# A change to a kernel

A Trainium2 kernel in raw Bass. Each change is traced through the code before it is run; then its result is given, and at the end why.

## The inputs

The reference program's inputs, by name, type and shape:

~~~text
x: float32 [6250, 256]
src: int32 [100000]
dst: int32 [100000]
edge_type_16: int32 [100000]
L0_gnn_relvectors: float32 [16, 256]
L0_gnn_w_ih: float32 [768, 256]
L0_gnn_w_hh: float32 [768, 256]
L0_gnn_b_ih: float32 [768]
L0_gnn_b_hh: float32 [768]
L0_ffn_sW1: float32 [256, 256]
L0_ffn_sb1: float32 [256]
L0_ffn_sW2: float32 [256, 128]
L0_ffn_sb2: float32 [128]
L0_ffn_sW3: float32 [128, 256]
L0_ffn_sb3: float32 [256]
L0_ffn_eW1: float32 [4, 256, 128]
L0_ffn_eb1: float32 [4, 128]
L0_ffn_eW2: float32 [4, 128, 64]
L0_ffn_eb2: float32 [4, 64]
L0_ffn_eW3: float32 [4, 64, 256]
L0_ffn_eb3: float32 [4, 256]
L0_ffn_gW: float32 [256, 4]
L0_ffn_gb: float32 [4]
L1_gnn_W: float32 [256, 256]
L1_gnn_b: float32 [256]
L1_ffn_Wr: float32 [256, 8]
L1_ffn_br: float32 [8]
L1_ffn_ln_g: float32 [8, 256]
L1_ffn_ln_b: float32 [8, 256]
L1_ffn_W1: float32 [8, 256, 1024]
L1_ffn_b1: float32 [8, 1024]
L1_ffn_W2: float32 [8, 1024, 256]
L1_ffn_b2: float32 [8, 256]
~~~

## The kernel

This version passes the check below. Parts that the changes do not touch are left out, as marked.

~~~python
from contextlib import ExitStack
import concourse.bass as bass
from concourse import mybir
F32 = mybir.dt.float32
BF16 = mybir.dt.bfloat16
FR = mybir.dt.float32r
I32 = mybir.dt.int32
ALU = mybir.AluOpType
ACT = mybir.ActivationFunctionType
AX = mybir.AxisListType.X
ds = bass.ds
P = 128
N = 6250
D = 256
C = D // P
NE = 100000
RELS = 16
NT = (N + P - 1) // P
NPAD = NT * P
GW = 4
GROUPS = NT // GW
W = GW * P
EP, EJ = 112, 7
CHUNKS = EP * EJ
# ... lines 25 to 31 stand in the diff
H = 1024
HC = H // P
E0 = 4
E1 = 8
TT = 256
# ... lines 37 to 39 left out
ECOLS = CAP // P
LCOLS = E1 * ECOLS + SUB
TURN_CREDIT = 3
# ... lines 43 to 49 stand in the diff
        def sem(name):
            return ctx.enter_context(nc.semaphore(name))
# ... lines 52 to 57 stand in the diff
        results = nc.dram_tensor("results", (2 * NPAD + TT, D), F32).ap()
        x_res = sb("x_res", [P, NT * D], F32)
        ident = sb("ident", [P, P], F32)
        ustrict = sb("ustrict", [P, P], F32)
        ones = sb("ones", [P, P], F32)
        eps = sb("eps", [P, 1], F32)
        zeros = sb("zeros", [P, D], F32)
# ... lines 65 to 70 left out
        ts_idx = sb("ts_idx", [P, GW, E1], F32)
        def x_cols(first, count):
            return x_res[:, ds(first * D, count * D)]
# ... lines 74 to 82 stand in the diff
        zlhs = zeros[:, 0:P // 2].bitcast(BF16)
        zrhs = zeros[:, 0:2 * D // 2].bitcast(BF16)
        ln_mean = sb("ln_mean", [P, NT], F32, graph)
# ... lines 86 to 91 left out
        def settled(eng):
            eng.sem_inc(waits_passed, 1)
        def halves(w):
            return [(half, 2 * half, min(2, w - 2 * half)) for half in range((w + 1) // 2)]
        class Chain:
            def __init__(self, eng, name, per):
                self.eng, self.sem, self.per = eng, sem(name), per
            def begin(self, round_):
                base = round_ * self.per
                self.base, self.n = base if isinstance(base, int) else self.eng.snap(base), 0
            def link(self, instruction):
                self.n += 1
                instruction.then_inc(self.sem, 1)
                self.eng.wait_ge(self.sem, self.base + self.n)
            def end(self):
                assert self.n <= self.per, self.n
                if self.n < self.per:
                    self.eng.sem_inc(self.sem, self.per - self.n)
# ... lines 110 to 137 left out
        setup = ctx.enter_context(ExitStack())
        weights = {}
        Wr = sb("Wr", [P, C, E1], F32, graph)
# ... lines 141 to 151 stand in the diff
        rest = sb("rest", [P, 2, 2, D], F32, layer0)
        def wt(name, shape):
            weights[name] = sb(name, shape, F32, layer0)
# ... lines 155 to 182 left out
        kmb = sb("kmb", [P, EJ], F32, setup)
        ov = sb("ov", [P, NT, EJ], F32, setup)
        ov2 = sb("ov2", [P, NT, EJ], F32, setup)
# ... lines 186 to 192 stand in the diff
                 (sb("stats_b", [P, GW, 6], F32, setup), sb("mean_var_b", [P, GW, 2], F32, setup),
                  sb("stdev_b", [P, GW], F32, setup), sb("rstd_b", [P, GW], F32, setup),
                  sb("h4_b", [P, GW, D], F32, setup), sb("part_b", [P, GW, PARTS * D], BF16, setup),
# ... lines 196 to 208 left out
        edges_turned = sem("edges_turned")
        edges_copied = sem("edges_copied")
        lohi_ready = sem("lohi_ready")
# ... lines 212 to 217 stand in the diff
        iotas = sem("iotas")
        s_var = sem("s_var")
        s_std = sem("s_std")
# ... lines 221 to 229 left out
        with nc.Block() as block:
            @block.sync
            def _(sp):
                sp.wait_ge(edges_clear, 1)
                full = NE // (EJ * P)
                left = NE - full * EJ * P
                for n, name in enumerate(("dst", "src", "edge_type_16")):
                    e = a[name]
                    sp.dma_start(edge_i[n][0:full, :],
                                 e[0:full * EJ * P].rearrange("(p c) -> p c", p=full)).then_inc(edges_loaded, 16)
                    sp.dma_start(edge_i[n][full:full + 1, 0:left],
                                 e[full * EJ * P:NE].rearrange("(p c) -> p c", p=1)).then_inc(edges_loaded, 16)
                sp.dma_start(x_res[:, 0:(NT - 1) * D].rearrange("p (t d) -> p t d", d=D),
                             a["x"][0:(NT - 1) * P, :].rearrange("(t p) d -> p t d", p=P)).then_inc(x_loaded, 16)
# ... lines 244 to 249 stand in the diff
                    sp.dma_start(table1[ds(g * W, w * P), :].rearrange("(t p) d -> p t d", p=P),
                                 part_[:, 0:w, :]).then_inc(s_out, 16)
# ... lines 252 to 257 stand in the diff
                nc.gpsimd.iota(iw[1][:, :], pattern=[[P, NT]], base=0, channel_multiplier=0).then_inc(iotas, 1)
# ... lines 259 to 264 stand in the diff
                nc.gpsimd.memset(zeros[:, :], 0.0).then_inc(consts_ready, 1)
                nc.gpsimd.memset(eps[:, :], EPS).then_inc(consts_ready, 1)
                pool.wait_ge(consts_ready, 4)
                nc.gpsimd.affine_select(out=ident[:, :], in_=ident[:, :], compare_op=ALU.not_equal, fill=1.0,
                                        base=0, pattern=[[-1, P]], channel_multiplier=1).then_inc(consts_ready, 1)
                nc.gpsimd.affine_select(out=ustrict[:, :], in_=ones[:, :], compare_op=ALU.is_gt, fill=0.0,
                                        base=0, pattern=[[1, P]], channel_multiplier=-1).then_inc(consts_ready, 1)
            @block.scalar
            def _(act):
                n = 0
                def load(dst, src):
                    nonlocal n
                    n += 1
                    act.dma_start(dst, src, allow_slow_non_contiguous=True).then_inc(loads_done, 16)
# ... lines 279 to 303 left out
                def stages(g, w, buffers):
                    _, mean_var_, stdev_, _, h4_, part_, rest_ = buffers
# ... lines 306 to 328 left out
                act.sem_inc(s_mid, TURN_CREDIT)
                act.sem_inc(s_lo, TURN_CREDIT)
                table1_groups(act, stages)
# ... lines 332 to 347 stand in the diff
                nc.vector.tensor_copy(ts_idx[:, :, :], iw[4][:, :].rearrange("p (t j) -> p t j", j=E1))
                nc.vector.tensor_scalar(kmb[:, :], iw[3][:, :], BIG, None, ALU.subtract)
                chain.link(nc.vector.tensor_scalar(kidx[:, :], iw[3][:, :], 1.0, None, ALU.add))
                dve.wait_ge(edges_loaded, 6 * 16)
                for n in range(3):
                    nc.vector.tensor_copy(edge_f[n][0:EP, :], edge_i[n][0:EP, :]).then_inc(edges_float, 1)
# ... lines 354 to 360 left out
                top = bmm[0:EP, 0, :].unsqueeze(1).to_broadcast([EP, NT, EJ])
                low = bmm[0:EP, 1, :].unsqueeze(1).to_broadcast([EP, NT, EJ])
# ... lines 363 to 368 left out
                nc.vector.tensor_reduce(lohi[0:EP, 0, :], ov2[0:EP], AX, ALU.min)
                chain.link(nc.vector.tensor_tensor(ov[0:EP], ov[0:EP], kp, ALU.mult))
# ... lines 371 to 377 stand in the diff
                        nc.vector.tensor_copy(
                            view[:, j0:j0 + k, :],
                            bank[2 * n + half][:, 0:k * EP].rearrange("p (j k) -> p j k", k=EP)).then_inc(edges_copied, 1)
# ... lines 381 to 404 stand in the diff
                turned = 0
                for dst, blocks in ((wihT, 6), (whhT, 6)):
                    for c in range(C):
                        for j0 in range(0, blocks, 4):
# ... lines 409 to 412 left out
                            nc.vector.tensor_tensor(dst[1][:, c, o], bank[(turned - 1) % 6][:, 0:k * P],
                                                    dst[0][:, c, o].bitcast(F32), ALU.subtract).then_inc(raw_copied, 1)
# ... lines 415 to 424 left out
                def stages(g, w, buffers):
# ... lines 426 to 436 left out
                    def first_rest():
                        dve.wait_ge(s_h, g + 1)
                        for half, lo, k in halves(w):
                            dve.wait_ge(s_hi, 2 * g + half + 1)
                            dve.wait_ge(s_lo, TURN_CREDIT + 2 * g - 2)
                            nc.vector.tensor_tensor(rest_[:, half, 0:k, :], h4_[:, lo:lo + k, :],
                                                    part_[:, lo:lo + k, 0:D], ALU.subtract).then_inc(s_r1, 1)
                    def second_rest():
                        for half, lo, k in halves(w):
                            dve.wait_ge(s_mid, TURN_CREDIT + 2 * g + half + 1)
                            nc.vector.tensor_tensor(rest_[:, half, 0:k, :], rest_[:, half, 0:k, :],
                                                    part_[:, lo:lo + k, D:2 * D], ALU.subtract).then_inc(s_r2, 1)
# ... lines 449 to 451 left out
            def _(pe):
# ... lines 453 to 462 left out
                pe.wait_ge(lohi_ready, 1)
                for n in range(2):
                    last = nc.tensor.transpose(bank[6][0:NT, n * EP:(n + 1) * EP], lohi[0:EP, n, :],
# ... lines 466 to 474 stand in the diff
                turned = 0
                for n, blocks in enumerate((6, 6, 2)):
# ... lines 477 to 485 left out
                            turned += 1
        setup.close()
# ... lines 488 to 561 stand in the diff
                    onehot[:, ds(slot, U), :], iota_row[:, :].unsqueeze(1).to_broadcast([P, U, P]), base,
                    dstT[:, ds(k, U)].unsqueeze(2).to_broadcast([P, U, P]), ALU.add, ALU.is_equal)
                if q.with_types:
                    last = nc.vector.tensor_tensor(
                        typehot[:, ds(slot, U), :], iota_row[:, 0:RELS].unsqueeze(1).to_broadcast([P, U, RELS]),
                        typeT[:, ds(k, U)].unsqueeze(2).to_broadcast([P, U, RELS]), ALU.is_equal)
                last.then_inc(q.hot, 1)
# ... lines 569 to 588 stand in the diff
                                     start=False, stop=False, skip_group_check=True)
                    last = nc.tensor.matmul(low[:, 0:D], hot, ring_rows[:, ds(row0 + (s * PARTS + 2) * D, D)],
                                            start=False, stop=False, skip_group_check=True)
                    if q.with_types:
                        last = nc.tensor.matmul(low[:, D:width], hot, types[:, ds(type0 + s * RELS, RELS)],
                                                start=False, stop=False, skip_group_check=True)
                last.then_inc(q.used, 1)
            nc.tensor.matmul(wide[:, 0:2 * D], zlhs, zrhs[:, 0:2 * D], start=False, stop=True, skip_group_check=True)
            nc.tensor.matmul(low[:, 0:width], zlhs, zrhs[:, 0:width], start=False, stop=True,
                             skip_group_check=True).then_inc(q.done, 1)
# ... lines 599 to 616 left out
        def router_choice(f, chain, w, experts):
            def wide(v):
# ... lines 619 to 643 left out
        q1 = Gather("g1", table1, True)
# ... lines 645 to 648 left out
        S = {n: sem("d_" + n) for n in names}
# ... lines 650 to 715 left out
        def pe_d3(pe, g, w):
# ... lines 717 to 719 left out
            for i in range(w):
# ... lines 721 to 724 left out
                last = nc.tensor.matmul(bank[2][:, o], ones[0:1, :], gb[:, :], start=False, stop=True,
                                        skip_group_check=True)
# ... lines 727 to 747 left out
        def pe_d4(pe, g, w):
# ... lines 749 to 758 left out
            for half, lo, k in halves(w):
                for i in range(lo, lo + k):
                    acc = bank[3 + half][:, (i - lo) * D:(i - lo + 1) * D]
                    nc.tensor.matmul(acc, a2T[:, 0, i * P:(i + 1) * P], sW3[:, :], start=i == lo, stop=False,
                                     skip_group_check=True)
# ... lines 764 to 903 left out
        def dve_d3(dve, chain, g, w):
# ... lines 905 to 915 left out
            wide = [v.unsqueeze(2).to_broadcast([P, w, E0]) for v in (w1, w2)]
# ... lines 917 to 948 left out
        def evacuate1(dve, g, i):
# ... lines 950 to 952 left out
            wide, low = BANKS1[i] if not (isinstance(t, int) and t == 0) else BANKS1[GW - 1]
# ... lines 954 to 987 left out
                evacuate(dve, g, i)
            return gather
# ... lines 990 to 999 stand in the diff
                pe.sem_inc(S["h2T_ps"], CREDIT)
                run_graph(lambda g, i: pe_windows(pe, q1, g, i, BANKS1),
                          [lambda g, w, f=f: f(pe, g, w) for f in (pe_d1, pe_d2, pe_d3, pe_d4, pe_d5)], pe)
            @block.scalar
# ... lines 1004 to 1010 stand in the diff
            @block.vector
            def _(dve):
                chain = Chain(dve, "layer0_chain", 64)
                sum_chain[0] = Chain(dve, "g1_sum_chain", 2)
                dve.sem_inc(S["r1_done"], CREDIT)
# ... lines 1016 to 1024 stand in the diff
        W2 = sb("W2", [P, HC, D], F32, ffn)
        W1_high, W1_low = ([sb(f"W1_{n}0", [P, C, H], FR, ffn)] for n in ("high", "low"))
# ... lines 1027 to 1033 left out
        X = {n: sem("x_" + n) for n in names}
# ... lines 1035 to 1046 left out
        def load_expert(eng, b, e):
            raw, small = expert_loads(b, e)
            for loads, name in ((raw, "raw_loaded"), (small, "small_loaded")):
                for dst, src in loads:
                    eng.dma_start(dst, src, allow_slow_non_contiguous=True).then_inc(X[first_expert(e) + name], 16)
# ... lines 1052 to 1055 left out
        def dve_split(dve, b, e):
            dve.wait_ge(X["high_ready"], e * 2 + 1)
            nc.vector.tensor_tensor(W1_low[b][:, :, :], W1[:, :, :], W1_high[b][:, :, :].bitcast(F32),
                                    ALU.subtract).then_inc(X["weights_ready"], 1)
# ... lines 1060 to 1062 left out
            nc.vector.tensor_tensor(W2_low[b][:, :, :], W2[:, :, :], W2_high[b][:, :, :].bitcast(F32),
                                    ALU.subtract).then_inc(X["weights_ready"], 1)
            dve.wait_ge(X["b2_split"], e + 1)
# ... lines 1066 to 1072 stand in the diff
        chosen = sb("chosen", [P, GW, E1], F32, layer1)
        rank = sb("rank", [P, GW, E1], F32, layer1)
        total = sb("total", [P, GW, E1], F32, layer1)
        region = sb("region", [P, E1], F32, layer1)
        count = sb("count", [P, E1], F32, layer1)
# ... lines 1078 to 1088 left out
        q2 = Gather("g2", table2, False)
        names = ("var std xn_ready xnT_ps xnT_sb logit_ps lg_ready ex_ready chosen_ready rank_ps "
                 "cols_ready spares_ready xn_out lists_hot listed").split()
        R = {n: sem("r_" + n) for n in names}
        def pe_e1(pe, g, w):
# ... lines 1094 to 1101 left out
            for i in range(w):
# ... lines 1103 to 1106 left out
                last = nc.tensor.matmul(bank[2][:, o], ones[0:1, :], br[:, :], start=False, stop=True,
                                        skip_group_check=True)
# ... lines 1109 to 1114 left out
        def pe_e3(pe, g, w):
            first, last_ = isinstance(g, int) and g == 0, isinstance(g, int) and g == GROUPS
            for k in range(2 * w):
                pe.wait_ge(R["lists_hot"], first_window(g) * 2 + k + 1)
                nc.tensor.matmul(bank[3][:, 0:LCOLS - SUB], lowhot[:, k, :], highhot[:, k, :],
                                 start=first and k == 0, stop=last_ and k == 2 * w - 1,
                                 skip_group_check=True).then_inc(R["listed"], 1)
# ... lines 1122 to 1154 left out
        def dve_e3(dve, chain, g, w):
# ... lines 1156 to 1176 left out
            for k in range(2 * w):
                nc.vector.tensor_scalar(lowhot[:, k, :], iota_row[:, :], low_f[:, k:k + 1], None, ALU.is_equal)
                nc.vector.tensor_scalar(highhot[:, k, :], iota_cols[:, 0:LCOLS - SUB], high_f[:, k:k + 1],
                                        place_f[:, ds(first_window(g) * 2 + k, 1)], ALU.is_equal,
                                        ALU.mult).then_inc(R["lists_hot"], 1)
            chain.end()
        def evacuate2(dve, g, i):
# ... lines 1184 to 1186 left out
            wide, low = BANKS2[i] if not (isinstance(t, int) and t == 0) else BANKS2[GW - 1]
            dve.wait_ge(q2.done, t + 1)
            if not (isinstance(t, int) and t == 0):
                dve.wait_ge(q2.evacuated, t)
# ... lines 1191 to 1195 left out
            nc.vector.scalar_tensor_tensor(xs, window_sum[:, :], inv_deg[:, ds(t, 1)], xs,
                                           ALU.mult, ALU.add).then_inc(q2.evacuated, 1)
        def nothing(g, w):
            return None
        with nc.Block() as block:
            @block.gpsimd
            def _(pool):
                nc.gpsimd.iota(from_list[:, :], pattern=[[1, LCOLS]], base=0,
# ... lines 1204 to 1216 stand in the diff
                steps = [nothing, lambda g, w: pe_e1(pe, g, w), lambda g, w: pe_e2(pe, g, w), lambda g, w: pe_e3(pe, g, w), nothing]
                run_graph(lambda g, i: pe_windows(pe, q2, g, i, BANKS2), steps, pe)
            @block.scalar
            def _(act):
                load_expert(act, 0, 0)
                act_split(act, 0, 0)
                run_graph(lambda g, i: None, [lambda g, w: ln_sqrt(act, R["var"], R["std"], g, w), lambda g, w: act_e1(act, g, w),
                                              nothing, nothing, nothing], act)
                act.wait_ge(R["xn_out"], 16 * (GROUPS + 1))
            @block.vector
            def _(dve):
# ... lines 1228 to 1274 left out
        def expert_tiles(eng, body, before_expert=None, after_expert=None):
            with eng.Fori(0, E1 // 2) as pair:
                for b in range(2):
# ... lines 1278 to 1281 left out
                    first = eng.value_load(lists[0:1, ds(e + 2 * E1, 1)], min_val=0, max_val=E1 * (NPAD // TT + 1))
# ... lines 1283 to 1296 left out
        with nc.Block() as block:
            @block.sync
            def _(sp):
                with sp.Fori(0, E1 // 2) as pair:
                    for b in range(2):
                        e = pair * 2 + b
                        sp.wait_ge(X["weights_ready"], e * 3 + 3)
                        settled(sp)
                        sp.wait_ge(X["expert_done"], e + CREDIT)
                        settled(sp)
                        unless_last(sp, b, pair, lambda: load_expert(sp, 1 - b, narrow(e + 1, 1, E1 - 1)))
            @block.gpsimd
            def _(pool):
# ... lines 1310 to 1324 left out
                def load(n, at):
# ... lines 1326 to 1330 left out
                    for s in range(SUB):
                        nc.gpsimd.indirect_dma_start(
                            out=xs[:, s, :], out_offset=None, in_=normal,
                            in_offset=bass.IndirectOffsetOnAxis(rows_of[:, s:s + 1], axis=0)).then_inc(X["xs_loaded"], 16)
# ... lines 1335 to 1357 left out
            def _(pe):
# ... lines 1359 to 1411 left out
            def _(act):
                act.sem_inc(X["gelu_done"], HC)
                def tile(b, e, j, n):
                    for pair in range(PAIRS):
                        act.wait_ge(X["g1_ps"], n * PAIRS + pair + 1)
                        for hc in (2 * pair, 2 * pair + 1):
                            o = (hc % 2) * TT
                            nc.scalar.activation(hid[:, hc, :], bank[1 + pair][:, o:o + TT], ACT.Gelu,
                                                 bias=b1[b][:, hc:hc + 1]).then_inc(X["gelu_done"], 1)
                        act.wait_ge(X["gelu_done"], n * HC + HC + 2 * pair + 2)
                        both = slice(2 * pair, 2 * pair + 2)
                        nc.scalar.activation(hid_high[:, both, :], hid[:, both, :], ACT.Copy).then_inc(X["hid_high"], 1)
                expert_tiles(act, tile, weights_ready(act), lambda b, e, pair: unless_last(
                    act, b, pair, lambda: act_split(act, 1 - b, e + 1)))
# ... lines 1426 to 1467 left out
            def _(act):
                def load(g, b, pair, w):
                    act.wait_ge(c_used, g * GW + GW)
                    act.dma_start(y[b][:, 0:w, :],
                                  results[ds(g * (2 * W), w * 2 * P), :].rearrange("(t p s) d -> p t (s d)", p=P, s=2)
                                  ).then_inc(y_landed[b], 16)
                all_groups(act, load)
            @block.vector
            def _(dve):
                dve.sem_inc(c_used, YB * GW)
                def group(g, b, pair, w):
                    dve.wait_ge(y_landed[b], pair * 16 + 16)
                    for s in range(2):
                        for i in range(w):
                            t = g * GW + i
                            if s == 1 and i == 0:
                                dve.wait_ge(c_half, g + 1)
                            last = nc.vector.scalar_tensor_tensor(
                                x_cols(t, 1), y[b][:, i, s * D:(s + 1) * D], row_wt[:, ds(t * 2 + s, 1)], x_cols(t, 1),
                                ALU.mult, ALU.add)
                            if s == 1:
                                last.then_inc(c_used, 1)
                        if s == 0:
                            last.then_inc(c_half, 1)
                all_groups(dve, group)
            @block.sync
            def _(sp):
                with sp.Fori(0, GROUPS) as g:
                    sp.wait_ge(c_used, g * GW + (YB + 1) * GW)
                    sp.dma_start(out[ds(g * W, W), :].rearrange("(t p) d -> p t d", p=P),
                                 x_cols(g * GW, GW).rearrange("p (t d) -> p t d", d=D)).then_inc(c_out, 16)
                sp.wait_ge(c_used, NT + YB * GW)
                sp.dma_start(out[GROUPS * W:N, :], x_res[0:N - GROUPS * W, (NT - 1) * D:NT * D]).then_inc(c_out, 16)
                sp.wait_ge(c_out, 16 * (GROUPS + 1))
# ... lines 1502 to 1521 left out
~~~

## The check

Each version is built for the chip and then run in the instruction-level simulator with its race detector on. The run must end, and the outputs must be finite and agree with the reference within bounds. A version can fail by a data race, a semaphore race, a deadlock, NaN or inf, wrong values, a read of memory that it has not written, or a refusal by the build. The simulator fills memory that was never written with NaN and refuses most reads of bytes that still belong to an earlier tile.

## Change 1, to the kernel above

~~~diff
--- before.py
+++ after.py
@@ -25,7 +25,9 @@
 U = 4
 M = 4
 MH = 8
-KCOLS = CHUNKS + U
+BLOCKS = CHUNKS // U
+PASS = BLOCKS + M
+KCOLS = (1 + PASS) * U
 PARTS = 3
 BIG = float(1 << 20)
 EPS = 1e-5
@@ -43,7 +45,7 @@
 CREDIT = 1
 LOOP = "the loop's bounds and the edge windows keep it inside"
 def program(nc, a, out):
-    assert NT == GROUPS * GW + 1 and EP * EJ * P >= NE
+    assert NT == GROUPS * GW + 1 and EP * EJ * P >= NE and BLOCKS % M == 0 and PASS % M == 0
     def narrow(value, low, high):
         return nc.s_assert_within(value, low, high, skip_runtime_bounds_check_because=LOOP)
     with ExitStack() as ctx:
@@ -52,6 +54,7 @@
         def sb(name, shape, dt, where=None):
             return (where or ctx).enter_context(nc.sbuf_tensor(name, shape, dt))
         bank = [ctx.enter_context(nc.psum_tensor(f"bank{i}", [P, 512], F32)) for i in range(8)]
+        free_after = nc.dram_tensor("free_after", (NT, PASS), I32).ap()
         table1 = nc.dram_tensor("table1", (NPAD, PARTS * D), BF16).ap()
         table2 = nc.dram_tensor("table2", (NPAD, PARTS * D), BF16).ap()
         normal = nc.dram_tensor("normal", (NPAD, D), F32).ap()
@@ -74,9 +77,10 @@
         graph = ctx.enter_context(ExitStack())
         dstT = sb("dstT", [P, KCOLS], F32, graph)
         typeT = sb("typeT", [P, KCOLS], F32, graph)
-        srcT = sb("srcT", [P, KCOLS], I32, graph)
+        srcT = sb("srcT", [P, CHUNKS], I32, graph)
         windows = sb("windows", [1, 3 * NT], I32, graph)
-        rounds = sb("rounds", [1, NT + 1], I32, graph)
+        passes = sb("passes", [1, 1], I32, graph)
+        frees = sb("frees", [1, PASS], I32, graph)
         early = sb("early", [1, NT], I32, graph)
         tbase = sb("tbase", [P, NT], F32, graph)
         iota_row = sb("iota_row", [P, P], BF16, graph)
@@ -141,11 +145,11 @@
         br = sb("br", [1, E1], F32, graph)
         layer0 = graph.enter_context(ExitStack())
         def layer_buffers(n, where):
-            return (sb(f"rows{n}", [P, M * U, PARTS * D], BF16, where), sb(f"idx{n}", [P, M * U], I32, where),
-                    sb(f"onehot{n}", [P, MH * U, P], BF16, where), sb(f"spare{n}", [P, 4], F32, where),
+            return (sb(f"rows{n}", [P, M * U, PARTS * D], BF16, where),
+                    sb(f"onehot{n}", [P, MH * U, P], BF16, where), sb(f"spare{n}", [P, 1], F32, where),
                     sb(f"stats{n}", [P, GW, 6], F32, where), sb(f"mean_var{n}", [P, GW, 2], F32, where),
                     sb(f"stdev{n}", [P, GW], F32, where), sb(f"rstd{n}", [P, GW], F32, where))
-        rows, idx, onehot, spare, stats, mean_var, stdev, rstd = layer_buffers(0, layer0)
+        rows, onehot, spare, stats, mean_var, stdev, rstd = layer_buffers(0, layer0)
         typehot = sb("typehot", [P, MH * U, RELS], BF16, layer0)
         h4 = sb("h4", [P, GW, D], F32, layer0)
         part = sb("part", [P, GW, PARTS * D], BF16, layer0)
@@ -186,7 +190,14 @@
         bmm = sb("bmm", [P, 2, EJ], F32, setup)
         lohi = sb("lohi", [P, 2, NT], F32, setup)
         col = sb("col", [64, 8], F32, setup)
-        coli = sb("coli", [64, 2], I32, setup)
+        coli = sb("coli", [64, 4], I32, setup)
+        tables = sb("tables", [1, 8, NT], F32, setup)
+        upto = sb("upto", [P, PASS], F32, setup)
+        upto_i = sb("upto_i", [P, PASS], I32, setup)
+        base_i = sb("base_i", [P, PASS], I32, setup)
+        on_pass = sb("on_pass", [64, 2, NT], F32, setup)
+        at_block = sb("at_block", [64, 2, PASS], F32, setup)
+        free_i = sb("free_i", [64, PASS], I32, setup)
         ring_words = rows[:, :, :].rearrange("p s d -> p (s d)").bitcast(F32)
         wraw = [ring_words[:, j0 * D:j1 * D].rearrange("p (j i) -> p j i", i=D) for j0, j1 in ((0, 6), (6, 12), (12, 14))]
         turns = [(stats, mean_var, stdev, rstd, h4, part, rest),
@@ -212,6 +223,7 @@
         lohi_turned = sem("lohi_turned")
         col_ready = sem("col_ready")
         row_ready = sem("row_ready")
+        free_stored = sem("free_stored")
         raw_turned = sem("raw_turned")
         raw_copied = sem("raw_copied")
         raw_high = sem("raw_high")
@@ -244,6 +256,8 @@
                 sp.dma_start(x_res[0:N - (NT - 1) * P, (NT - 1) * D:NT * D],
                              a["x"][(NT - 1) * P:N, :]).then_inc(x_tail_loaded, 16)
                 sp.sem_inc(s_left, CREDIT + 1)
+                sp.wait_ge(lohi_ready, 2)
+                sp.dma_start(free_after[:, :], free_i[0:NT, :]).then_inc(free_stored, 16)
                 def store(g, w, buffers):
                     part_ = buffers[5]
                     sp.wait_ge(s_lo, TURN_CREDIT + 2 * g + (2 if w > 1 else 1))
@@ -252,6 +266,7 @@
                     sp.wait_ge(s_out, 16 * g + 16)
                     sp.sem_inc(s_left, 1)
                 table1_groups(sp, lambda g, w, buffers: [lambda: store(g, w, buffers)])
+                sp.wait_ge(free_stored, 16)
             @block.gpsimd
             def _(pool):
                 nc.gpsimd.iota(iw[0][:, :], pattern=[[1, P]], base=0, channel_multiplier=0).then_inc(iotas, 1)
@@ -259,6 +274,8 @@
                 nc.gpsimd.iota(iw[2][:, :], pattern=[[P, NT], [0, EJ]], base=0, channel_multiplier=0).then_inc(iotas, 1)
                 nc.gpsimd.iota(iw[3][:, :], pattern=[[1, EJ]], base=0, channel_multiplier=EJ).then_inc(iotas, 1)
                 nc.gpsimd.iota(iw[4][:, :], pattern=[[0, GW], [1, E1]], base=0, channel_multiplier=0).then_inc(iotas, 1)
+                nc.gpsimd.iota(upto_i[:, :], pattern=[[1, PASS]], base=0, channel_multiplier=0).then_inc(iotas, 1)
+                nc.gpsimd.iota(base_i[:, :], pattern=[[1, PASS]], base=MH - M + 1, channel_multiplier=PASS).then_inc(iotas, 1)
                 nc.gpsimd.iota(place[:, :], pattern=[[2 * P, NT], [1, 2]], base=1, channel_multiplier=2)
                 nc.gpsimd.memset(ident[:, :], 0.0).then_inc(consts_ready, 1)
                 nc.gpsimd.memset(ones[:, :], 1.0).then_inc(consts_ready, 1)
@@ -332,16 +349,16 @@
                 act.wait_ge(loads_done, 16 * n)
             @block.vector
             def _(dve):
-                chain = Chain(dve, "setup_chain", 64)
+                chain = Chain(dve, "setup_chain", 96)
                 chain.begin(0)
                 nc.vector.memset(edge_i[0][:, :], -1)
                 nc.vector.memset(edge_i[1][:, :], 0)
                 nc.vector.memset(edge_i[2][:, :], 0)
                 nc.vector.memset(x_res[:, (NT - 1) * D:NT * D], 0.0).then_inc(edges_clear, 1)
-                nc.vector.memset(dstT[:, CHUNKS:KCOLS], -1.0)
-                nc.vector.memset(typeT[:, CHUNKS:KCOLS], 0.0)
-                nc.vector.memset(srcT[:, CHUNKS:KCOLS], 0)
-                dve.wait_ge(iotas, 5)
+                for edge in (slice(0, U), slice(U + CHUNKS, KCOLS)):
+                    nc.vector.memset(dstT[:, edge], -1.0)
+                    nc.vector.memset(typeT[:, edge], 0.0)
+                dve.wait_ge(iotas, 7)
                 nc.vector.tensor_copy(iota_row[:, :], iw[0][:, :])
                 nc.vector.tensor_copy(tbase[:, :], iw[1][:, :])
                 nc.vector.tensor_copy(wlow[:, :, :], iw[2][:, :].rearrange("p (t j) -> p t j", j=EJ))
@@ -371,7 +388,8 @@
                 nc.vector.tensor_reduce(lohi[0:EP, 1, :], ov[0:EP], AX, ALU.max).then_inc(lohi_ready, 1)
                 for n in range(3):
                     dst = (dstT, srcT, typeT)[n]
-                    view = dst[:, 0:CHUNKS].rearrange("p (k j) -> p j k", j=EJ)
+                    c0 = 0 if n == 1 else U
+                    view = dst[:, c0:c0 + CHUNKS].rearrange("p (k j) -> p j k", j=EJ)
                     for half in range(2):
                         dve.wait_ge(edges_turned, 2 * n + half + 1)
                         j0, k = (0, 4) if half == 0 else (4, 3)
@@ -381,24 +399,63 @@
                 dve.wait_ge(lohi_turned, 1)
                 nc.vector.tensor_reduce(col[0:NT, 0:1], bank[6][0:NT, 0:EP], AX, ALU.min)
                 chain.link(nc.vector.tensor_reduce(col[0:NT, 1:2], bank[6][0:NT, EP:2 * EP], AX, ALU.max))
-                nc.vector.tensor_scalar(col[0:NT, 2:3], col[0:NT, 1:2], 1.0, None, ALU.max)
-                chain.link(nc.vector.tensor_scalar(col[0:NT, 3:4], col[0:NT, 0:1], BIG, None, ALU.add))
-                chain.link(nc.vector.tensor_scalar(col[0:NT, 4:5], col[0:NT, 2:3], 1.0, None, ALU.subtract))
-                chain.link(nc.vector.tensor_tensor(col[0:NT, 5:6], col[0:NT, 3:4], col[0:NT, 4:5], ALU.min))
-                chain.link(nc.vector.tensor_tensor(col[0:NT, 6:7], col[0:NT, 2:3], col[0:NT, 5:6], ALU.subtract))
-                chain.link(nc.vector.tensor_scalar(coli[0:NT, 0:1], col[0:NT, 6:7], float(U - 1), None, ALU.add))
-                chain.link(nc.vector.tensor_single_scalar(coli[0:NT, 1:2], coli[0:NT, 0:1], U.bit_length() - 1,
+                nc.vector.tensor_scalar(coli[0:NT, 0:1], col[0:NT, 0:1], BIG, None, ALU.add)
+                chain.link(nc.vector.tensor_scalar(coli[0:NT, 1:2], col[0:NT, 1:2], 1.0, None, ALU.subtract))
+                chain.link(nc.vector.tensor_single_scalar(coli[0:NT, 2:4], coli[0:NT, 0:2], U.bit_length() - 1,
                                                           ALU.arith_shift_right))
-                nc.vector.tensor_copy(col[0:NT, 7:8], coli[0:NT, 1:2]).then_inc(col_ready, 1)
+                nc.vector.tensor_copy(col[0:NT, 5:7], coli[0:NT, 2:4]).then_inc(col_ready, 1)
                 dve.wait_ge(row_ready, 1)
-                chain.link(nc.vector.tensor_copy(windows[0:1, :], bank[7][0:1, 0:3 * NT]))
-                nc.vector.tensor_scalar(early[:, :], windows[:, NT:2 * NT], float(MH), None, ALU.min)
-                chain.link(nc.vector.tensor_scalar(rounds[:, 0:NT], windows[:, 2 * NT:3 * NT], float(M - 1), None,
-                                                   ALU.add))
-                chain.link(nc.vector.tensor_tensor(rounds[:, NT:NT + 1], rounds[:, NT - 1:NT],
-                                                   windows[:, 2 * NT - 1:2 * NT], ALU.add))
-                chain.link(nc.vector.tensor_single_scalar(rounds[:, :], rounds[:, :], M.bit_length() - 1,
-                                                          ALU.arith_shift_right))
+                first, last, seen, bump, nth, top, spare_a, spare_b = (tables[:, k, :] for k in range(8))
+                def scan(values, other, op):
+                    step = 1
+                    while step < NT:
+                        nc.vector.tensor_copy(other[:, 0:step], values[:, 0:step])
+                        chain.link(nc.vector.tensor_tensor(other[:, step:NT], values[:, step:NT],
+                                                           values[:, 0:NT - step], op))
+                        values, other, step = other, values, step * 2
+                    return values
+                nc.vector.memset(seen[:, 0:1], -1.0)
+                chain.link(nc.vector.tensor_copy(tables[:, 0:2, :],
+                                                 bank[7][0:1, 0:2 * NT].rearrange("p (k t) -> p k t", t=NT)))
+                chain.link(nc.vector.tensor_copy(seen[:, 1:NT], last[:, 0:NT - 1]))
+                seen = scan(seen, spare_a, ALU.max)
+                chain.link(nc.vector.tensor_tensor(bump, first, seen, ALU.is_lt))
+                chain.link(nc.vector.tensor_copy(nth, bump))
+                nth = scan(nth, spare_b, ALU.add)
+                chain.link(nc.vector.scalar_tensor_tensor(top, nth, float(PASS), last, ALU.mult, ALU.add))
+                chain.link(nc.vector.tensor_scalar(top[:, 0:1], top[:, 0:1], 0.0, None, ALU.max))
+                top = scan(top, first, ALU.max)
+                chain.link(nc.vector.tensor_scalar(last, nth, float(PASS), 1.0, ALU.mult, ALU.subtract))
+                chain.link(nc.vector.tensor_tensor(last, last, bump, ALU.mult))
+                chain.link(nc.vector.tensor_tensor(top[:, 0:NT - 1], top[:, 0:NT - 1], last[:, 1:NT], ALU.max))
+                chain.link(nc.vector.tensor_scalar(top[:, NT - 1:NT], nth[:, NT - 1:NT], float(PASS), float(BLOCKS - 1),
+                                                   ALU.mult, ALU.add))
+                nc.vector.memset(windows[:, 0:1], 0)
+                nc.vector.memset(windows[:, 2 * NT:2 * NT + 1], 1)
+                nc.vector.tensor_copy(windows[:, 1:NT], top[:, 0:NT - 1])
+                nc.vector.tensor_scalar(windows[:, NT:NT + 1], top[:, 0:1], 1.0, None, ALU.add)
+                nc.vector.scalar_tensor_tensor(windows[:, NT + 1:2 * NT], top[:, 1:NT], 1.0, top[:, 0:NT - 1],
+                                               ALU.add, ALU.subtract)
+                nc.vector.tensor_scalar(passes[:, :], nth[:, NT - 1:NT], 1.0, None, ALU.add)
+                chain.link(nc.vector.tensor_scalar(last, nth, -float(PASS), 1.0, ALU.mult, ALU.add))
+                nc.vector.tensor_tensor(windows[:, 2 * NT + 1:3 * NT], last[:, 1:NT], top[:, 0:NT - 1], ALU.add)
+                chain.link(nc.vector.tensor_scalar(early[:, :], windows[:, NT:2 * NT], float(MH), None, ALU.min))
+                nc.vector.tensor_copy(upto[:, :], upto_i[:, :])
+                nc.vector.memset(at_block[0:NT, 1, :], 1.0)
+                chain.link(nc.vector.tensor_tensor(nth, nth, bump, ALU.subtract))
+                chain.link(nc.vector.scalar_tensor_tensor(bump[:, 1:NT], nth[:, 1:NT], -float(PASS), top[:, 0:NT - 1],
+                                                          ALU.mult, ALU.add))
+                nc.vector.memset(nth[:, 0:1], BIG)
+                nc.vector.memset(bump[:, 0:1], BIG).then_inc(col_ready, 1)
+                dve.wait_ge(row_ready, 2)
+                chain.link(nc.vector.tensor_copy(col[0:NT, 0:2], bank[7][0:NT, 2 * NT:2 * NT + 2]))
+                nc.vector.tensor_scalar(on_pass[0:NT, 0, :], upto[0:NT, 0:NT], col[0:NT, 1:2], None, ALU.is_equal)
+                nc.vector.tensor_scalar(on_pass[0:NT, 1, :], upto[0:NT, 0:NT], col[0:NT, 1:2], None, ALU.is_gt)
+                nc.vector.tensor_scalar(at_block[0:NT, 0, :], upto[0:NT, :], float(M), col[0:NT, 0:1],
+                                        ALU.subtract, ALU.is_ge).then_inc(col_ready, 1)
+                dve.wait_ge(row_ready, 3)
+                nc.vector.tensor_tensor(free_i[0:NT, :], bank[7][0:NT, 2 * P:2 * P + PASS], base_i[0:NT, :],
+                                        ALU.add).then_inc(lohi_ready, 1)
                 dve.wait_ge(consts_ready, 6)
                 nc.vector.tensor_copy(sel[:, :].rearrange("p (e k) -> p e k", k=64),
                                       ident[0:E0, 0:E0].unsqueeze(2).to_broadcast([E0, E0, 64]))
@@ -466,9 +523,19 @@
                                                ident[0:EP, 0:EP])
                 last.then_inc(lohi_turned, 1)
                 pe.wait_ge(col_ready, 1)
-                for n, (c0, m) in enumerate(((5, ident), (7, ident), (7, ustrict))):
-                    last = nc.tensor.matmul(bank[7][0:1, n * NT:(n + 1) * NT], col[0:NT, c0:c0 + 1], m[0:NT, 0:NT],
+                for n in range(2):
+                    last = nc.tensor.matmul(bank[7][0:1, n * NT:(n + 1) * NT], col[0:NT, 5 + n:6 + n], ident[0:NT, 0:NT],
                                             start=True, stop=True)
+                last.then_inc(row_ready, 1)
+                pe.wait_ge(col_ready, 2)
+                for n, row in enumerate((3, 4)):
+                    last = nc.tensor.matmul(bank[7][0:NT, 2 * NT + n:2 * NT + n + 1], tables[0:1, row, :], ones[0:1, 0:1],
+                                            start=True, stop=True)
+                last.then_inc(row_ready, 1)
+                pe.wait_ge(col_ready, 3)
+                for n in range(2):
+                    last = nc.tensor.matmul(bank[7][0:NT, 2 * P:2 * P + PASS], on_pass[0:NT, n, :], at_block[0:NT, n, :],
+                                            start=n == 0, stop=n == 1)
                 last.then_inc(row_ready, 1)
                 pe.wait_ge(loads_done, 16 * weights["loads"])
                 pe.wait_ge(edges_copied, 6)
@@ -488,74 +555,51 @@
         class Gather:
             def __init__(self, name, table, with_types):
                 self.table, self.with_types = table, with_types
-                self.idx_landed = sem(name + "_idx_landed")
                 self.landed = [sem(f"{name}_rows_landed{m}") for m in range(M)]
                 self.rows_ready = sem(name + "_rows_ready")
-                self.used = sem(name + "_rows_used")
+                self.frees = sem(name + "_frees")
+                self.used = sem(name + "_used")
                 self.hot = sem(name + "_onehot_ready")
                 self.done = sem(name + "_window_done")
                 self.evacuated = sem(name + "_window_evacuated")
-        def window_values(eng, t):
-            first = eng.value_load(windows[0:1, ds(t, 1)], min_val=0, max_val=CHUNKS - 1)
-            blocks = eng.value_load(windows[0:1, ds(t + NT, 1)], min_val=1, max_val=CHUNKS // U)
-            before = eng.value_load(windows[0:1, ds(t + 2 * NT, 1)], min_val=0, max_val=NT * CHUNKS // U)
-            return first, blocks, before
+        def window_first(eng, t):
+            return eng.value_load(windows[0:1, ds(t, 1)], min_val=0, max_val=NT * PASS)
         def ring(eng, n, blocks):
             return narrow(eng.snap((n % blocks) * U), 0, (blocks - 1) * U)
-        def sp_indices(sp, q):
-            def block_indices(n, k):
-                slot = ring(sp, n, M)
-                sp.wait_ge(q.rows_ready, n + 1)
-                sp.dma_start(idx[:, ds(slot, U)], srcT[:, ds(k, U)],
-                             allow_slow_non_contiguous=True).then_inc(q.idx_landed, 16)
-                sp.wait_ge(q.idx_landed, n * 16 + 16)
-                settled(sp)
-            with sp.Fori(0, NT) as t:
-                first, blocks, before = window_values(sp, t)
-                with sp.Fori(0, blocks) as j:
-                    block_indices(sp.snap(before + j), narrow(sp.snap(first + j * U), 0, CHUNKS - 1))
-            _, blocks, before = window_values(sp, NT - 1)
-            with sp.Fori(0, M - 1) as extra:
-                block_indices(sp.snap(before + blocks + extra), 0)
-        def pool_begin(pool, q, column):
-            pool.sem_inc(q.rows_ready, M - 1)
-            pool.dma_start(spare[:, column:column + 1], zeros[:, 0:1],
-                           allow_slow_non_contiguous=True).then_inc(q.landed[M - 1], 16)
-        def pool_rounds(pool, q, r0, r1):
-            with pool.Fori(r0, r1) as r:
-                for m in range(M):
-                    n = pool.snap(r * M + m)
-                    pool.wait_ge(q.idx_landed, n * 16 + 16)
-                    pool.wait_ge(q.used, n + 1 + MH - M)
+        def pool_chunks(pool, q):
+            count = pool.value_load(passes[0:1, 0:1], min_val=1, max_val=NT)
+            with pool.Fori(0, count) as p:
+                pool.dma_start(frees[:, :], free_after[ds(p, 1), :]).then_inc(q.frees, 16)
+                pool.wait_ge(q.frees, p * 16 + 16)
+                settled(pool)
+                def ready(i, blocks):
+                    pool.wait_ge(q.landed[i % M], p * (BLOCKS // M * 16 * U) + (i // M + 1) * (16 * U))
+                    pool.sem_inc(q.rows_ready, blocks)
+                for i in range(BLOCKS):
+                    pool.wait_ge(q.used, pool.value_load(frees[0:1, i:i + 1], min_val=1, max_val=NT * (PASS + 1) + MH))
                     settled(pool)
-                    for s in range(m * U, (m + 1) * U):
+                    for s in range(U):
+                        k = i * U + s
                         nc.gpsimd.indirect_dma_start(
-                            out=rows[:, s, :], out_offset=None, in_=q.table,
-                            in_offset=bass.IndirectOffsetOnAxis(idx[:, s:s + 1], axis=0)).then_inc(q.landed[m], 16)
-                    if m == 0:
-                        pool.wait_ge(q.landed[M - 1], r * (16 * U) + 16)
-                    else:
-                        pool.wait_ge(q.landed[m - 1], r * (16 * U) + 16 * U)
-                    pool.sem_inc(q.rows_ready, 1)
-        def pool_end(pool, q, r):
-            pool.wait_ge(q.landed[M - 1], r * (16 * U) + 16)
-            pool.sem_inc(q.rows_ready, 1)
-        def rounds_value(eng, t, low):
-            return eng.value_load(rounds[0:1, ds(t, 1)], min_val=low, max_val=NT * CHUNKS // (U * M) + 1)
+                            out=rows[:, k % (M * U), :], out_offset=None, in_=q.table,
+                            in_offset=bass.IndirectOffsetOnAxis(srcT[:, k:k + 1], axis=0)).then_inc(q.landed[i % M], 16)
+                    if i > 0:
+                        ready(i - 1, 1)
+                ready(BLOCKS - 1, 1 + PASS - BLOCKS)
         def dve_onehots(dve, q, t, late):
             if late:
-                blocks = dve.value_load(windows[0:1, ds(t + NT, 1)], min_val=1, max_val=CHUNKS // U)
+                blocks = dve.value_load(windows[0:1, ds(t + NT, 1)], min_val=1, max_val=PASS + 1)
                 with dve.If(blocks > MH):
                     dve_onehots_of(dve, q, t, MH, blocks)
             else:
                 dve_onehots_of(dve, q, t, 0, dve.value_load(early[0:1, ds(t, 1)], min_val=1, max_val=MH))
         def dve_onehots_of(dve, q, t, j0, j1):
-            first = dve.value_load(windows[0:1, ds(t, 1)], min_val=0, max_val=CHUNKS - 1)
-            before = dve.value_load(windows[0:1, ds(t + 2 * NT, 1)], min_val=0, max_val=NT * CHUNKS // U)
+            before = dve.snap(window_first(dve, t) + t)
+            first = dve.value_load(windows[0:1, ds(t + 2 * NT, 1)], min_val=0, max_val=PASS)
             base = tbase[:, ds(t, 1)]
             def block_onehots(j):
                 n = dve.snap(before + j)
-                k = narrow(dve.snap(first + j * U), 0, CHUNKS - 1)
+                k = narrow(dve.snap((first + j) * U), 0, KCOLS - U)
                 slot = ring(dve, n, MH)
                 dve.wait_ge(q.used, n + 1)
                 last = nc.vector.scalar_tensor_tensor(
@@ -569,20 +613,22 @@
             with dve.Fori(j0, j1) as j:
                 block_onehots(j)
         def pe_window(pe, q, t, acc):
-            first, blocks, before = window_values(pe, t)
+            first = window_first(pe, t)
+            blocks = pe.value_load(windows[0:1, ds(t + NT, 1)], min_val=1, max_val=PASS + 1)
             wide, low = acc
             ring_rows, hots, types = (ring_[:, :, :].rearrange("p s d -> p (s d)") for ring_ in (rows, onehot, typehot))
             width = D + RELS if q.with_types else D
             nc.tensor.matmul(wide[:, 0:2 * D], zlhs, zrhs[:, 0:2 * D], start=True, stop=False, skip_group_check=True)
             nc.tensor.matmul(low[:, 0:width], zlhs, zrhs[:, 0:width], start=True, stop=False, skip_group_check=True)
             with pe.Fori(0, blocks) as j:
-                n = pe.snap(before + j)
-                slot, hot_slot = ring(pe, n, M), ring(pe, n, MH)
+                m = pe.snap(first + j)
+                n = pe.snap(m + t)
+                slot, hot_slot = ring(pe, m, M), ring(pe, n, MH)
                 row0 = narrow(pe.snap(slot * (PARTS * D)), 0, (M - 1) * U * PARTS * D)
                 hot0 = narrow(pe.snap(hot_slot * P), 0, (MH - 1) * U * P)
                 type0 = narrow(pe.snap(hot_slot * RELS), 0, (MH - 1) * U * RELS) if q.with_types else None
                 pe.wait_ge(q.hot, n + 1)
-                pe.wait_ge(q.rows_ready, n + M + 1)
+                pe.wait_ge(q.rows_ready, m + 1)
                 for s in range(U):
                     hot = hots[:, ds(hot0 + s * P, P)]
                     nc.tensor.matmul(wide[:, 0:2 * D], hot, ring_rows[:, ds(row0 + s * PARTS * D, 2 * D)],
@@ -990,10 +1036,7 @@
         with nc.Block() as block:
             @block.gpsimd
             def _(pool):
-                pool_begin(pool, q1, 0)
-                total_rounds = rounds_value(pool, NT, 1)
-                pool_rounds(pool, q1, 0, total_rounds)
-                pool_end(pool, q1, total_rounds)
+                pool_chunks(pool, q1)
             @block.tensor
             def _(pe):
                 pe.sem_inc(q1.used, MH)
@@ -1004,7 +1047,7 @@
             def _(act):
                 act.sem_inc(S["hi_done"], CREDIT)
                 act.sem_inc(S["lo_done"], CREDIT)
-                act.dma_start(spare[:, 1:2], zeros[:, 0:1], allow_slow_non_contiguous=True).then_inc(S["table2_out"], 16)
+                act.dma_start(spare[:, 0:1], zeros[:, 0:1], allow_slow_non_contiguous=True).then_inc(S["table2_out"], 16)
                 run_graph(lambda g, i: None,
                           [lambda g, w, f=f: f(act, g, w) for f in (act_d1, act_d2, act_d3, act_d4, act_d5)], act)
                 act.wait_ge(S["table2_out"], 16 * (GROUPS + 2))
@@ -1016,9 +1059,6 @@
                 normalised(dve, 0, 1)
                 run_graph(dve_gather(dve, q1, evacuate1),
                           [lambda g, w, f=f: f(dve, chain, g, w) for f in (dve_d1, dve_d2, dve_d3, dve_d4, dve_d5)], dve)
-            @block.sync
-            def _(sp):
-                sp_indices(sp, q1)
         layer0.close()
         ffn = ctx.enter_context(ExitStack())
         W1 = sb("W1", [P, C, H], F32, ffn)
@@ -1066,7 +1106,7 @@
             nc.vector.tensor_tensor(b2_low[b][:, :], b2[:, :], b2_high[b][:, :].bitcast(F32),
                                     ALU.subtract).then_inc(X["weights_ready"], 1)
         layer1 = ctx.enter_context(ExitStack())
-        rows, idx, onehot, spare, stats, mean_var, stdev, rstd = layer_buffers(1, layer1)
+        rows, onehot, spare, stats, mean_var, stdev, rstd = layer_buffers(1, layer1)
         f1 = router_buffers("f1", layer1)
         xnT = sb("xnT", [P, C, W], F32, layer1)
         window_sum = sb("window_sum", [P, D], F32, layer1)
@@ -1204,13 +1244,7 @@
                                channel_multiplier=0).then_inc(R["cols_ready"], 1)
                 nc.gpsimd.iota(to_list[:, :], pattern=[[0, LCOLS // SUB], [1, SUB]], base=2 * NPAD + 1,
                                channel_multiplier=SUB).then_inc(R["spares_ready"], 1)
-                pool_begin(pool, q2, 2)
-                total_rounds = rounds_value(pool, NT, 1)
-                pool_rounds(pool, q2, 0, total_rounds)
-                pool_end(pool, q2, total_rounds)
-            @block.sync
-            def _(sp):
-                sp_indices(sp, q2)
+                pool_chunks(pool, q2)
             @block.tensor
             def _(pe):
                 pe.sem_inc(q2.used, MH)
~~~

### Trace

1. Hunks in order.
- Constants: `BLOCKS` = 784/4 = 196, `PASS` = 200, `KCOLS` = 804; assert 196 % 4 = 0 and 200 % 4 = 0 holds.
- New DRAM `free_after` (49, 200) I32; `srcT` shrinks to 784 columns; `rounds` becomes `passes`, `frees`.
- `idx` removed; `spare` becomes [P, 1].
- Setup buffers `coli`, `tables`, `upto`, `upto_i`, `base_i`, `on_pass`, `at_block`, `free_i`; semaphore `free_stored`.
- SP waits `lohi_ready` 2 and stores `free_i`; two more iotas, `iotas` wait 7.
- DVE: chain size 96, pad memsets, `dstT`/`typeT` shifted by U, new window tables, `col_ready` to 3, `row_ready` to 3.
- PE: three matmul rounds into `bank[7]`.
- `Gather`: `sp_indices`, `pool_begin`, `pool_rounds`, `pool_end` replaced by `pool_chunks`; DVE and PE window indexing changed.

2. Setup handshake. DVE `col_ready` 1, PE `row_ready` 1, DVE `col_ready` 2, PE `row_ready` 2, DVE `col_ready` 3, PE `row_ready` 3, DVE `lohi_ready` 2, SP store. Can two increments of `lohi_ready` be confused? The second follows `lohi_turned`, which PE raises after `pe.wait_ge(lohi_ready, 1)`, so they are ordered. SP's `s_left` credit precedes its new wait, and up to its second `lohi_ready` increment the DVE block needs nothing later from SP. `iotas`: 5 + 2 = 7, each new iota increments.

3. `bank[7]`. Columns 0:98, 98:100 and 256:456 lie inside 512. Does DVE read while PE writes? The copy into `tables` is linked before `col_ready` 2, and the copy into `col` is linked before `col_ready` 3. The two round-2 matmuls each use `start=True`; the Trainium skill, PSUM — Partial Sum Buffer, states that this clears bits and not data, so column 98 survives. Round 3 uses `start=n == 0`, a proper group. The weight turns use `% 6` banks, which excludes 7.

4. Link count. Each `scan` runs step 1, 2, 4, 8, 16, 32: six links, ending in the original buffer, so `seen`, `nth`, `top` stay rows 2, 4, 5. New links number 3 + 18 + 16 = 37 against 9 removed; at most 64 − 9 + 37 = 92, within 96. `top`'s scan uses `first` as scratch after its last read in `bump`. PE reads rows 3 and 4, `bump` and `nth`, as rewritten.

5. Same-engine order on DVE. The Trainium skill, VectorE: DVE Perf Modes, warns that consecutive DVE instructions do not make a read-after-write safe without a semaphore. Each unlinked write is therefore paired with its reader.
- `memset(seen[:, 0:1])`, the scan copies, `upto`, `at_block[:, 1]`: a link follows each before its reader.
- `windows[:, NT:2*NT]` is written unlinked, then the link on `last` precedes the read for `early`.
- Is `last` rewritten while still read? Its reader, the `top[:, 0:NT - 1]` maximum, was linked.
- `memset(nth[:, 0:1], BIG)` follows the link whose instruction reads only `nth[:, 1:NT]`; `passes` read `nth[NT-1]` several links earlier.
- `memset(bump[:, 0:1])` carries the increment as the last DVE instruction; `bump[0]` was last read by the linked subtraction.
- `coli[:, 0:1]` unlinked, then a link, then the shift; the copy to `col[:, 5:7]` carries `col_ready`.
Every pair has a wait between its members.

6. Values, sorted `dst`, all `nth` = 0. About 4 blocks per window: take `top` = 4, 8, …, 195.
- t = 0: first 0, blocks 5, third entry 1; DVE k = 4…20, which is block 0…4 at offset U. PE m = 0…4, n = 0…4.
- t = 1: first 4, blocks 5, third entry 1 + 4 = 5; k = 20 is block 4, m = 4…8, n = 5…9, continuing without a gap.
- t = 48: `top` forced to 195, last m = 195, waiting `rows_ready` 196; the pool gives 195 + `1 + PASS - BLOCKS` = 200.
Is a window's first block covered? `bump` = 0 means first ≥ `seen` = `top[t-1]`.

7. A bumped window. `top[t-1]` is raised to nth·200 − 1, so the third entry is 1 − nth·200 + nth·200 − 1 = 0: k = 0 reads the pad columns of −1, giving a zero one-hot. Blocks 196…199 read columns 788…803, also pad. The ring rows under them were filled by earlier blocks, so the products are finite. The slot m % 4 matches `k % (M * U)` because 200 % 4 = 0.

8. `frees`. For pass p, block i: `base_i` = 5 + 200p + i, plus the count of windows with `nth` − `bump` = p and i − 4 ≥ `top[t-1]` − 200p, plus those on earlier passes. Window 0 is excluded by `BIG`: `is_equal` fails, and `is_gt` of p against `BIG` fails. `used` starts at `MH` = 8 and equals 8 + n + 1 after use n. On pass 0, block m − 4 has its last use at n = m − 4 + count, so the need is m + 5 + count, which is the stored value.
- i = 0…3: 5…8, met by the credit.
- i = 8: block 4, count 1 (`top[0]` = 4), value 14, use n = 5, its second use.
Can this deadlock? Use n = 5 needs `rows_ready` 5, given by `ready(4, 1)` at i = 5. The DVE lookahead depends on `used` n + 1 as before. The largest value stays below `NT * (PASS + 1) + MH`.

9. Orientation of round 3: `on_pass[t, p]` is the stationary operand, so output partition p pairs with `base_i` partition p. `upto[0:NT, 0:NT]` holds the column number p. `free_i` takes one PSUM input and one SBUF input starting at partition 0, with values far below 2^24.

10. Pool semaphores. `landed[i % 4]` gains 64 per block and 49·64 = 3136 per pass: i = 0 waits 64, i = 195 waits 3136. Can block i + 4 fill block i's count? `ready(i)` runs at trip i + 1, before block i + 4 is issued. All DMAs on one semaphore are awaited in full, as the Trainium skill, DMA: Bandwidth & Descriptors, requires. Is `frees` overwritten while read? The loads of pass p are consumed by waits before the next `dma_start`, and `pool.wait_ge(q.frees, p * 16 + 16)` precedes the new loads. `free_after` is complete by `sp.wait_ge(free_stored, 16)` inside the setup block.

11. Removed waits. `idx_landed` goes with `idx`; the gathers now read `srcT`, fully written in setup (784 columns). The old `rows_ready` waits on SP go, and PE alone consumes it, at m + 1. At the block's end the last `ready` plus the earlier ones cover every gather. The third trace of `layer_buffers` users and `pe_windows` is left out.

12. Build. The pool loop unrolls 196 `value_load` calls in one body; whether registers are released is something the Trainium skill does not say. Space: new setup buffers add 1568 + 3·800 + 392 + 1600 + 800 bytes, about 6.8 KB per partition; the total cannot be formed from the printed lines.

13. Weighing. No printed line shows a certain fault. The open risks are register or SBUF exhaustion at build, and a race report on the ring. The riskiest new access is the gather overwriting `rows[:, k % (M * U), :]` while PE may reuse a shared boundary block; `pool.wait_ge(q.used, pool.value_load(frees...))` closes it, with values matched to the last use in step 8. The forecast is a pass.

Verdict before the run: it passes the check (chance of passing: 62 in 100).

### Result

The version passed the check.

## Why change 1 passed

A near version failed with a semaphore race:

~~~text
SemaphoreRace: Pool (I-774) waits for semaphore $136 g1_rows_released >= 4 but is not ordered after PE (I-4370) (decremented it to 3), which can make it false again: on hardware the wait may pass before that, after it, or never.
~~~

From that version to this one (the hunks that bear on the fault; 8 others are left out):

~~~diff
--- before.py
+++ after.py
@@ -263,4 +275,6 @@
                 nc.gpsimd.iota(iw[3][:, :], pattern=[[1, EJ]], base=0, channel_multiplier=EJ).then_inc(iotas, 1)
                 nc.gpsimd.iota(iw[4][:, :], pattern=[[0, GW], [1, E1]], base=0, channel_multiplier=0).then_inc(iotas, 1)
+                nc.gpsimd.iota(upto_i[:, :], pattern=[[1, PASS]], base=0, channel_multiplier=0).then_inc(iotas, 1)
+                nc.gpsimd.iota(base_i[:, :], pattern=[[1, PASS]], base=MH - M + 1, channel_multiplier=PASS).then_inc(iotas, 1)
                 nc.gpsimd.iota(place[:, :], pattern=[[2 * P, NT], [1, 2]], base=1, channel_multiplier=2)
                 nc.gpsimd.memset(ident[:, :], 0.0).then_inc(consts_ready, 1)
@@ -427,4 +441,20 @@
                 nc.vector.tensor_tensor(windows[:, 2 * NT + 1:3 * NT], last[:, 1:NT], top[:, 0:NT - 1], ALU.add)
                 chain.link(nc.vector.tensor_scalar(early[:, :], windows[:, NT:2 * NT], float(MH), None, ALU.min))
+                nc.vector.tensor_copy(upto[:, :], upto_i[:, :])
+                nc.vector.memset(at_block[0:NT, 1, :], 1.0)
+                chain.link(nc.vector.tensor_tensor(nth, nth, bump, ALU.subtract))
+                chain.link(nc.vector.scalar_tensor_tensor(bump[:, 1:NT], nth[:, 1:NT], -float(PASS), top[:, 0:NT - 1],
+                                                          ALU.mult, ALU.add))
+                nc.vector.memset(nth[:, 0:1], BIG)
+                nc.vector.memset(bump[:, 0:1], BIG).then_inc(col_ready, 1)
+                dve.wait_ge(row_ready, 2)
+                chain.link(nc.vector.tensor_copy(col[0:NT, 0:2], bank[7][0:NT, 2 * NT:2 * NT + 2]))
+                nc.vector.tensor_scalar(on_pass[0:NT, 0, :], upto[0:NT, 0:NT], col[0:NT, 1:2], None, ALU.is_equal)
+                nc.vector.tensor_scalar(on_pass[0:NT, 1, :], upto[0:NT, 0:NT], col[0:NT, 1:2], None, ALU.is_gt)
+                nc.vector.tensor_scalar(at_block[0:NT, 0, :], upto[0:NT, :], float(M), col[0:NT, 0:1],
+                                        ALU.subtract, ALU.is_ge).then_inc(col_ready, 1)
+                dve.wait_ge(row_ready, 3)
+                nc.vector.tensor_tensor(free_i[0:NT, :], bank[7][0:NT, 2 * P:2 * P + PASS], base_i[0:NT, :],
+                                        ALU.add).then_inc(lohi_ready, 1)
                 dve.wait_ge(consts_ready, 6)
                 nc.vector.tensor_copy(sel[:, :].rearrange("p (e k) -> p e k", k=64),
@@ -498,4 +528,14 @@
                                             start=True, stop=True)
                 last.then_inc(row_ready, 1)
+                pe.wait_ge(col_ready, 2)
+                for n, row in enumerate((3, 4)):
+                    last = nc.tensor.matmul(bank[7][0:NT, 2 * NT + n:2 * NT + n + 1], tables[0:1, row, :], ones[0:1, 0:1],
+                                            start=True, stop=True)
+                last.then_inc(row_ready, 1)
+                pe.wait_ge(col_ready, 3)
+                for n in range(2):
+                    last = nc.tensor.matmul(bank[7][0:NT, 2 * P:2 * P + PASS], on_pass[0:NT, n, :], at_block[0:NT, n, :],
+                                            start=n == 0, stop=n == 1)
+                last.then_inc(row_ready, 1)
                 pe.wait_ge(loads_done, 16 * weights["loads"])
                 pe.wait_ge(edges_copied, 6)
@@ -518,6 +558,6 @@
                 self.landed = [sem(f"{name}_rows_landed{m}") for m in range(M)]
                 self.rows_ready = sem(name + "_rows_ready")
-                self.released = sem(name + "_rows_released")
-                self.used = sem(name + "_onehot_used")
+                self.frees = sem(name + "_frees")
+                self.used = sem(name + "_used")
                 self.hot = sem(name + "_onehot_ready")
                 self.done = sem(name + "_window_done")
@@ -530,9 +570,12 @@
             count = pool.value_load(passes[0:1, 0:1], min_val=1, max_val=NT)
             with pool.Fori(0, count) as p:
+                pool.dma_start(frees[:, :], free_after[ds(p, 1), :]).then_inc(q.frees, 16)
+                pool.wait_ge(q.frees, p * 16 + 16)
+                settled(pool)
                 def ready(i, blocks):
                     pool.wait_ge(q.landed[i % M], p * (BLOCKS // M * 16 * U) + (i // M + 1) * (16 * U))
                     pool.sem_inc(q.rows_ready, blocks)
                 for i in range(BLOCKS):
-                    pool.wait_ge(q.released, p * PASS + (i + 1))
+                    pool.wait_ge(q.used, pool.value_load(frees[0:1, i:i + 1], min_val=1, max_val=NT * (PASS + 1) + MH))
                     settled(pool)
                     for s in range(U):
@@ -578,5 +621,4 @@
             nc.tensor.matmul(wide[:, 0:2 * D], zlhs, zrhs[:, 0:2 * D], start=True, stop=False, skip_group_check=True)
             nc.tensor.matmul(low[:, 0:width], zlhs, zrhs[:, 0:width], start=True, stop=False, skip_group_check=True)
-            pe.sem_inc(q.released, -1)
             with pe.Fori(0, blocks) as j:
                 m = pe.snap(first + j)
@@ -590,8 +632,6 @@
                 for s in range(U):
                     hot = hots[:, ds(hot0 + s * P, P)]
-                    begun = nc.tensor.matmul(wide[:, 0:2 * D], hot, ring_rows[:, ds(row0 + s * PARTS * D, 2 * D)],
-                                             start=False, stop=False, skip_group_check=True)
-                    if s == 0:
-                        begun.then_inc(q.released, 1)
+                    nc.tensor.matmul(wide[:, 0:2 * D], hot, ring_rows[:, ds(row0 + s * PARTS * D, 2 * D)],
+                                     start=False, stop=False, skip_group_check=True)
                     last = nc.tensor.matmul(low[:, 0:D], hot, ring_rows[:, ds(row0 + (s * PARTS + 2) * D, D)],
                                             start=False, stop=False, skip_group_check=True)
@@ -1001,5 +1041,4 @@
             def _(pe):
                 pe.sem_inc(q1.used, MH)
-                pe.sem_inc(q1.released, M)
                 pe.sem_inc(S["h2T_ps"], CREDIT)
                 run_graph(lambda g, i: pe_windows(pe, q1, g, i, BANKS1),
~~~

The weakest place is the gather that overwrites `rows[:, k % (M * U), :]`. Window t reuses block `top[t-1]`, so the slot of a shared block is free only after that block's last use.

The near version counted that reuse by taking a credit back. It ran `pe.sem_inc(q1.released, M)` to reach 4, then `pe.sem_inc(q.released, -1)` at window 0 to reach 3. Pool's `wait_ge(q.released, p * PASS + (i + 1))` asks for 4 only at p = 0, i = 3, which is the wait in the message. The rule comes from the message: a wait not ordered after another engine's decrement that can make it false again may pass before it, after it, or never.

This version removes `released`. Pool runs `pool.wait_ge(q.used, pool.value_load(frees[0:1, i:i + 1], ...))`. In the printed lines `used` only rises, by `sem_inc(q1.used, MH)` and `last.then_inc(q.used, 1)`. The reuse is moved into the threshold: `base_i` = 5 + 200p + i, plus the window count from `on_pass` and `at_block`. With `top[0]` = 4, i = 8 waits for 14 = 8 + 5 + 1, the end of use n = 5.

The increment sits on the block's last matmul. The Trainium skill, PSUM — Partial Sum Buffer, states that matmuls complete in program order and that attached increments fire on completion. On the chip: not run.

The trace in hindsight. The forecast was right. Step 8 decided it by matching `frees` to each block's last use. It did not note that `used` only rises, which is what separates this version from the near one.

Step 4 is false: "3 + 18 + 16 = 37 against 9 removed", giving "92". The diff adds 35 links (18 in scans, 17 others) and removes 10, so the bound is 64 − 10 + 35 = 89, still within 96.

Left-out lines: step 2's "needs nothing later from SP" (the `s_left` waiters are not printed) and step 3's `% 6` on PE's side. Step 6 and the example in step 8 assumed sorted `dst`; no output shows that step 7's bumped path ran. The pass settles step 12's register and space doubts.

To carry over. When a ring slot may be consumed more than once, check that no decrement by another engine, unordered with the producer's wait, can make that wait false again, and recompute the wait's threshold against the slot's last use.
